# A change to a kernel

A Trainium2 kernel in raw Bass for eight cores. Each change is traced through the code before it is run; then its result is given, and at the end why.

## The inputs

From the reference program:

~~~python
kernel_name = 'mk_macaron_d1_jaxref_1024_a3c2a1'
def setup_inputs(seed: int = 0):
    np.random.seed(seed)
    _w = jnp.asarray
    def _L0_attn_setup():
        import jax, jax.numpy as jnp
        import numpy as np
        import math
        N_HEADS, D_HEAD, D_MODEL = (16, 64, 1024)
        B, S = (4, 2048)
        NEG_MASK = -100000.0
        key = jax.random.key(seed)
        ks = jax.random.split(key, 9)
        bound = math.sqrt(6.0 / (D_MODEL + D_HEAD))
        def w(k):
            return jax.random.uniform(k, (N_HEADS, D_MODEL, D_HEAD), jnp.float32, -bound, bound)
        return {'x': jax.random.normal(ks[0], (B, S, D_MODEL), jnp.float32), 'Q_w': w(ks[1]), 'Q_b': jnp.zeros((N_HEADS, D_HEAD), jnp.float32), 'K_w': w(ks[2]), 'K_b': jnp.zeros((N_HEADS, D_HEAD), jnp.float32), 'V_w': w(ks[3]), 'V_b': jnp.zeros((N_HEADS, D_HEAD), jnp.float32), 'O_w': jax.random.uniform(ks[4], (N_HEADS, D_HEAD, D_MODEL), jnp.float32, -bound, bound), 'O_b': jnp.zeros((D_MODEL,), jnp.float32)}
    _L0_attn_in = _L0_attn_setup()
    def _L0_ffn_setup():
        import jax, jax.numpy as jnp
        import numpy as np
        D_MODEL, D_FF, RANK = (1024, 4096, 256)
        B, S = (4, 4096)
        key = jax.random.key(seed)
        ks = jax.random.split(key, 7)
        return {'x': jax.random.normal(ks[0], (B, S, D_MODEL), dtype=jnp.float32), 'U1': jax.random.normal(ks[1], (D_MODEL, RANK), dtype=jnp.float32) * 0.02, 'V1': jax.random.normal(ks[2], (RANK, D_FF), dtype=jnp.float32) * 0.02, 'b1': jnp.zeros((D_FF,), dtype=jnp.float32), 'U2': jax.random.normal(ks[3], (D_FF, RANK), dtype=jnp.float32) * 0.02, 'V2': jax.random.normal(ks[4], (RANK, D_MODEL), dtype=jnp.float32) * 0.02, 'b2': jnp.zeros((D_MODEL,), dtype=jnp.float32)}
    _L0_ffn_in = _L0_ffn_setup()
    _d = {
        "L0_attn_x": _L0_attn_in["x"],
        "L0_attn_Q_w": _L0_attn_in["Q_w"],
        "L0_attn_Q_b": _L0_attn_in["Q_b"],
        "L0_attn_K_w": _L0_attn_in["K_w"],
        "L0_attn_K_b": _L0_attn_in["K_b"],
        "L0_attn_V_w": _L0_attn_in["V_w"],
        "L0_attn_V_b": _L0_attn_in["V_b"],
        "L0_attn_O_w": _L0_attn_in["O_w"],
        "L0_attn_O_b": _L0_attn_in["O_b"],
        "L0_ffn_U1": _L0_ffn_in["U1"],
        "L0_ffn_V1": _L0_ffn_in["V1"],
        "L0_ffn_b1": _L0_ffn_in["b1"],
        "L0_ffn_U2": _L0_ffn_in["U2"],
        "L0_ffn_V2": _L0_ffn_in["V2"],
        "L0_ffn_b2": _L0_ffn_in["b2"],
    }
    _x0 = _d["L0_attn_x"]
    _d["L0_attn_x"] = jax.random.normal(jax.random.fold_in(jax.random.key(seed), 1), (8, 2048, 1024), dtype=_x0.dtype)
    del _x0
    return _d
~~~

## The kernel

This version passes the check below. Parts that the changes do not touch are left out, as marked.

~~~python
import numpy as np
import ml_dtypes
import concourse.bass as bass
import concourse.mybir as mybir
from concourse.bass_utils import run_bass_kernel_spmd
F32 = mybir.dt.float32
BF16 = mybir.dt.bfloat16
AF = mybir.ActivationFunctionType
OP = mybir.AluOpType
AX = mybir.AxisListType
S = 2048
D = 1024
NM = D // 128
NP = 8
RK = 256
DF = 4096
NF = DF // 128
TC = 512
NCH = S // TC
EPS = 1e-5
KB = 1024
C_B1, C_B2, C_QB, C_KB, C_OB, NCOL = 0, 32, 40, 48, 56, 64
class Queue:
# ... lines 24 to 29 left out
    def need(self, *tokens):
        for t in tokens:
            if t is None:
                continue
            if isinstance(t, list):
                self.need(*t)
                continue
            sem, val = t
            if self.passed.get(id(sem), 0) >= val:
                continue
            self.passed[id(sem)] = val
            self.items.append(lambda e, sem=sem, val=val: e.wait_ge(sem, val))
    def do(self, fn):
        self.n += 1
        self.items.append(lambda e, fn=fn: fn(e).then_inc(self.sem, 1))
        return (self.sem, self.n)
    def run(self, fn):
        self.items.append(fn)
# ... lines 48 to 52 left out
class Landing:
    def __init__(self, nc, name):
        self.sem = nc.alloc_semaphore("d_" + name)
        self.n = 0
    def load(self, q, out, src):
        self.n += 16
        q.items.append(lambda e, out=out, src=src: e.dma_start(out, src).then_inc(self.sem, 16))
        return (self.sem, self.n)
def build_nc(debug=()):
    nc = bass.Bass("TRN2", target_bir_lowering=False, dynamic_dma_scratch_size=2048)
    def dram(name, shape, dt=F32, kind="ExternalInput"):
        return nc.dram_tensor(name, shape, dt, kind=kind).ap()
    d_x = dram("x", [NCH, 128, NM, TC])
    d_u1 = dram("u1", [2, 128, 4, RK])
    d_v1 = dram("v1", [8, 128, 2, 512])
    d_u2 = dram("u2", [8, 128, 4, RK])
    d_v2 = dram("v2", [2, 128, D])
    d_wq = dram("wq", [NP, 128, NM, 128])
    d_wk = dram("wk", [NP, 128, NM, 128])
    d_wv = dram("wv", [NP, 128, NM, 128])
    d_wo = dram("wo", [NM, 128, NP, 128])
    d_cols = dram("cols", [128, NCOL])
# ... lines 75 to 85 stand in the diff
    def region(size):
        o = pos[0]
        pos[0] += size
        assert pos[0] <= 229344, pos[0]
        return o
    def at(name, shape, dt, off):
        return nc.alloc_sbuf_tensor_at(name, [128] + shape, dt, offset=off)
    R_X, R_YB, R_AT = region(64 * KB), region(32 * KB), region(32 * KB)
    R_V, R_QK, R_PT, R_W = region(24 * KB), region(24 * KB), region(8 * KB), region(16 * KB)
    R_SQ, R_RS, R_VAR = region(8 * KB), region(4 * KB), region(4 * KB)
    R_C = region(5 * KB)
    x = at("x", [NCH, NM, TC], F32, R_X)
    yb = at("yb", [NCH, NM, TC], BF16, R_YB)
    attn = at("attn", [NCH, NP, TC], BF16, R_AT)
    sq = at("sq", [NM, TC], BF16, R_SQ)
    rstd = at("rstd", [2, TC], F32, R_RS)
    var = at("var", [2, TC], F32, R_VAR)
# ... lines 103 to 109 stand in the diff
    mask = cbf[:, 2:4, :]
    epsc = small[:, 0:1]
    b2h = small[:, 1:9]
# ... lines 113 to 121 stand in the diff
    def load_x(c, i):
        t_x[c][i] = ld_x[c][i].load(SP, x[:, c, 2 * i:2 * i + 2, :], d_x[c, :, 2 * i:2 * i + 2, :])
    t_eps = POOL.do(lambda e: e.memset(epsc, EPS))
# ... lines 125 to 132 stand in the diff
        return q.do(lambda e: e.tensor_tensor(o, a, a, OP.mult))
    def ln_sum(b, tiles, ready):
        PE.need(bank_free[b])
        t = None
        for m in range(NM):
            PE.need(ready[m // 2])
            f = lambda e, m=m: e.matmul(ps[:, b, :], ones, tiles[:, m, :], start=(m == 0), stop=(m == NM - 1))
            if m < NM - 1:
                PE.run(f)
            else:
                t = PE.do(f)
        return t
    def ln_var(slot, b1, t1, b2, t2, free):
        return ln_var2(slot, b2, t2, ln_var1(slot, b1, t1, free))
    def ln_var1(slot, b1, t1, free):
        ACT.need(t1, free)
        bank_free[b1] = ACT.do(lambda e: e.activation(rstd[:, slot, :], ps[:, b1, :], AF.Square))
        return bank_free[b1]
    def ln_var2(slot, b2, t2, t_sq):
        DVE.need(t_sq, t2)
        bank_free[b2] = DVE.do(lambda e: e.tensor_tensor(var[:, slot, :], ps[:, b2, :], rstd[:, slot, :], OP.subtract))
        return bank_free[b2]
    def ln_rstd(lo, hi, ready):
        ACT.need(ready, t_eps)
        t = ACT.do(lambda e: e.activation(var[:, lo:hi, :], var[:, lo:hi, :], AF.Ln, bias=epsc))
        ACT.need(t)
        return ACT.do(lambda e: e.activation(rstd[:, lo:hi, :], var[:, lo:hi, :], AF.Exp, scale=-0.5))
# ... lines 160 to 172 left out
        t = DVE.do(lambda e: e.tensor_tensor(F["pb"][:, c % 2, m, :], ps[:, b, :], rstd[:, 0, :], OP.mult))
        bank_free[b] = t
# ... lines 175 to 185 left out
        bank_free[b] = None
# ... lines 187 to 195 left out
    def ffn_u2(F, g):
        c, fc = divmod(g, NF)
        PE.need(F["t_gelu"][g], F["t_u2w"][fc // 4])
        t = None
        for m in range(2):
            if fc == 0:
                PE.need(bank_free[3 + m])
            f = lambda e, m=m: e.matmul(ps[:, 3 + m, :], F["u2"][:, fc, 128 * m:128 * (m + 1)],
                                        F["hb"][:, g % 4, :], start=(fc == 0), stop=(fc == NF - 1))
            if m == 0:
                PE.run(f)
# ... lines 207 to 209 left out
        if fc == NF - 1:
            DVE.need(t, F["qm_free"][c % 2])
            t0 = DVE.do(lambda e: e.tensor_scalar(F["qm"][:, c % 2, 0, :], ps[:, 3, :], 0.5, None, OP.mult))
            ACT.need(t, F["qm_free"][c % 2])
            t1 = ACT.do(lambda e: e.activation(F["qm"][:, c % 2, 1, :], ps[:, 4, :], AF.Copy, scale=0.5))
            bank_free[3], bank_free[4] = t0, t1
            F["t_qm"][c] = [t0, t1]
    def ffn_v2(F, c, m, b):
        PE.need(F["t_qm"][c], F["t_v2"], bank_free[b])
        PE.run(lambda e: e.matmul(ps[:, b, :], F["v2"][:, 0, 128 * m:128 * (m + 1)], F["qm"][:, c % 2, 0, :],
                                  start=True, stop=False))
        t = PE.do(lambda e: e.matmul(ps[:, b, :], F["v2"][:, 1, 128 * m:128 * (m + 1)], F["qm"][:, c % 2, 1, :],
# ... lines 222 to 235 stand in the diff
    v2b = at("v2b", [2, D], BF16, R_PT + 4 * KB)
    v1b = at("v1b", [8, 2, 512], BF16, R_AT)
    u2b = at("u2b", [NF, RK], BF16, R_AT + 16 * KB)
    NST = 6
    stg = at("stg", [NST, 1024], F32, R_V)
# ... lines 241 to 246 stand in the diff
    def stage(src):
        i = st_n[0] % NST
        st_n[0] += 1
        SP.need(st_free[i])
        return i, ld_st[i].load(SP, stg[:, i, :], src)
    u1_st = [stage(d_u1[i].rearrange("p c r -> p (c r)")) for i in range(2)]
# ... lines 253 to 259 stand in the diff
        w_in["u2", j] = stage(d_u2[j].rearrange("p c r -> p (c r)"))
    def cast_v1u2(j):
        i, t = w_in["v1", j]
        DVE.need(t)
        st_free[i] = F1["t_v1"][j] = DVE.do(lambda e, i=i: e.tensor_copy(
            v1b[:, j].rearrange("p a f -> p (a f)"), stg[:, i, :]))
        i, t = w_in["u2", j]
        POOL.need(t)
        st_free[i] = F1["t_u2w"][j] = POOL.do(lambda e, i=i: e.tensor_copy(
            u2b[:, 4 * j:4 * j + 4, :].rearrange("p c r -> p (c r)"), stg[:, i, :]))
# ... lines 270 to 283 stand in the diff
        u1_cast.append(DVE.do(lambda e, i=i: e.tensor_copy(
            u1b[:, 4 * i:4 * i + 4, :].rearrange("p c r -> p (c r)"), stg[:, u1_st[i][0], :])))
    PE.need(t_cb)
    for k in range(NM):
        PE.need(u1_cast[k // 4])
        f = lambda e, k=k: e.matmul(ps[:, 0, 0:RK], ones, u1b[:, k, :], start=(k == 0), stop=(k == NM - 1))
        if k < NM - 1:
            PE.run(f)
        else:
            t_cs = PE.do(f)
    ACT.need(t_eps)
    ACT.do(lambda e: e.activation(small[:, 25:26], epsc, AF.Ln))
    xb0 = yb[:, 0]
    cast0 = [ln_cast(0, 0, xb0, t_x[0][0])]
    DVE.need(t_cs)
    F1["t_u1"] = []
    for i in range(2):
        t = DVE.do(lambda e, i=i: e.tensor_tensor(
            u1b[:, 4 * i:4 * i + 4, :], stg[:, u1_st[i][0], :].rearrange("p (c r) -> p c r", c=4),
            ps[:, 0:1, 0:RK].broadcast_to([128, 4, RK]), OP.subtract))
        F1["t_u1"].append(t)
        st_free[u1_st[i][0]] = t
    bank_free[0] = t
    cast0 += [ln_cast(0, i, xb0, t_x[0][i]) for i in range(1, 4)]
    sq0 = [ln_square(ACT, i, xb0, cast0[i], None, sq) for i in range(4)]
    def pair_mm(b, lhs, tiles, i, ready):
        PE.need(ready)
        t = None
        for k in (2 * i, 2 * i + 1):
            f = lambda e, k=k: e.matmul(ps[:, b, :], lhs(k), tiles[:, k, :], start=(k == 0), stop=(k == NM - 1))
            if k < NM - 1:
                PE.run(f)
# ... lines 316 to 319 left out
    for i in range(4):
        t1 = pair_mm(5, lambda k: ones, xb0, i, cast0[i])
        if i == 3:
            t2 = pair_mm(6, lambda k: ones, sq, i, sq0[i])
        for m in range(2):
            tk[m] = pair_mm((7, 3)[m], lambda k, m=m: u1b[:, k, 128 * m:128 * (m + 1)], xb0, i, F1["t_u1"])
        if i < 3:
# ... lines 327 to 332 stand in the diff
    cast_v1u2(0)
    u1_evict(F1, 0, (7, 3), tk, t_r)
    load_v1u2(3)
    for i in range(2):
        load_x(1, i)
# ... lines 338 to 344 stand in the diff
        L.setdefault(("c", c), []).append(t)
        L.setdefault(("s", c), []).append(ln_square(DVE, i, yb[:, c], t, L.get("sq1f"), sq1))
    def ln1_stat(c, b1, b2):
        a = ln_sum(b1, yb[:, c], L["c", c])
# ... lines 349 to 371 stand in the diff
            t_yb[c] = L["y", c]
            L["rstd1_free"] = L["y", c]
    def f1_break(c, banks):
        lo = 0 if c + 1 < NCH else 1
        hi = 2 if c >= 1 else 1
        t = ln_rstd(lo, hi, [L.get(("v", c + 1)), L.get(("v2", c - 1))])
        if c >= 1:
            L["r2", c - 1] = t
        if c + 1 < NCH:
            tk = u1_chunk(F1, c + 1, banks, yb[:, c + 1], None)
            L["u1", c + 1] = tk
            u1_evict(F1, c + 1, banks, tk, t)
    L["u1", 0] = tk
    extra = {}
    def put(c, s, fn, *args):
        extra.setdefault(NF * c + s, []).append(lambda: fn(*args))
    for j in range(1, 8):
        put(0, 4 * j - 3, cast_v1u2, j)
    put(0, 1, load_v1u2, 4)
    put(0, 1, load_x, 1, 2)
    put(0, 5, load_v1u2, 5)
    put(0, 5, load_x, 1, 3)
    put(0, 9, load_v1u2, 6)
    put(0, 13, load_v1u2, 7)
    put(0, 17, load_v2)
    for i in range(4):
        put(0, 18 + i, load_x, 2, i)
        put(1, 5 + i, load_x, 3, i)
    for i, s in enumerate((18, 20, 23, 26)):
# ... lines 401 to 411 stand in the diff
            put(c, 20, ln1_stat, c + 1, 6, 7)
        put(c, 23, f1_break, c, (5, 6))
        for m in range(8):
            put(c, 26 + (3 * m) // 4, ln2_scale, c - 1, m)
    def stream(F, chunks, head=()):
        n = chunks * NF
# ... lines 418 to 423 left out
                u = g - 2
                if u % NF == 1:
                    ffn_u2(F, u - 1)
                if u % NF:
                    ffn_u2(F, u)
        assert not extra, extra.keys()
# ... lines 430 to 438 stand in the diff
    KM = [at(f"KM{i}", [S], BF16, R_QK + 12 * KB * i + 8 * KB) for i in range(2)]
    pt = at("pt", [4, 2, TC], BF16, R_PT)
    wqk = at("wqk", [2, NM, 128], BF16, R_W)
    wvb = at("wvb", [NM, 256], BF16, R_W + 4 * KB)
    wst = at("wst", [2, NM, 128], F32, R_W + 8 * KB)
    nsq_a = at("nsq_a", [4, TC], BF16, R_SQ)
    nsq_b = at("nsq_b", [4, TC], BF16, R_PT)
    LR = [at("LR0", [TC], F32, R_RS + 2 * KB), at("LR1", [TC], F32, R_VAR + 2 * KB)]
    ld_w = [Landing(nc, f"w{i}") for i in range(2)]
    w_stage_free = [None, None]
    t_w = {}
    wq_free = [None, None]
    wv_free = [None]
# ... lines 452 to 460 left out
        ab_n[0] += 1
        return 6 + ab_n[0] % 2
    def side_bank():
        return 6 + (ab_n[0] + 1) % 2
    def w_load(i, src, free=None):
        SP.need(w_stage_free[i], free)
# ... lines 467 to 493 stand in the diff
        PE.need(t_w["qk"[which], p], t_yb[ch], bank_free[b])
        t = None
        for k in range(NM):
            f = lambda e, k=k: e.matmul(ps[:, b, :], wqk[:, which, k, :], yb[:, ch, k, :],
                                        start=(k == 0), stop=(k == NM - 1))
            if k < NM - 1:
                PE.run(f)
                yield 1
            else:
                t = PE.do(f)
        if ch == NCH - 1:
            wq_free[which] = t
        n = nsq_n[0] % 4
        nsq_n[0] += 1
# ... lines 508 to 513 stand in the diff
                r = slice(64 * h, 64 * h + 64)
                toks.append(DVE.do(lambda e, r=r, h=h: e.tensor_scalar(
                    QZ[s][r, h, csl], ps[r, b, :], cols[r, C_QB + p:C_QB + p + 1], None, OP.add)))
        elif q is ACT:
            toks.append(ACT.do(lambda e: e.activation(
                KM[s][:, csl], ps[:, b, :], AF.Identity, bias=cols[:, C_KB + p:C_KB + p + 1])))
        else:
            toks.append(DVE.do(lambda e: e.tensor_scalar(
                KM[s][:, csl], ps[:, b, :], cols[:, C_KB + p:C_KB + p + 1], None, OP.add)))
        bank_free[b] = toks[-1]
        t_QK.setdefault(p, []).extend(toks)
        DVE.need(toks, nsq_free[n])
        if which == 0:
            for h in range(2):
                r = slice(64 * h, 64 * h + 64)
                tn = DVE.do(lambda e, r=r, h=h: e.tensor_tensor(
                    nsq[r, n, :], QZ[s][r, h, csl], QZ[s][r, h, csl], OP.mult))
        else:
            tn = DVE.do(lambda e: e.tensor_tensor(nsq[:, n, :], KM[s][:, csl], KM[s][:, csl], OP.mult))
        L["n", p, which, ch] = (n, tn)
        yield 1
    def norm(p, which, ch):
        n, tn = L["n", p, which, ch]
# ... lines 537 to 544 left out
        bank_free[b] = t
# ... lines 546 to 570 left out
        bank_free[b] = t
        t_nb[p] = t
        yield 1
    def v_proj(gr, kt0):
        b = main_bank()
        PE.need(t_w["v", gr], t_yb[kt0 // 4], bank_free[b])
        for kt in (kt0, kt0 + 1):
            o = 256 * (kt - kt0)
            for k in range(NM):
                f = lambda e, k=k, kt=kt, o=o: e.matmul(
                    ps[:, b, o:o + 256], yb[:, kt // 4, k, 128 * (kt % 4):128 * (kt % 4 + 1)],
                    wvb[:, k, :], start=(k == 0), stop=(k == NM - 1))
                if k < NM - 1:
                    PE.run(f)
                    if k % 2:
                        yield 1
                else:
                    t = PE.do(f)
                    if kt == kt0:
                        yield 1
        DVE.need(t, vslot_free[gr % 2], t_vb[0])
        dst = V[gr % 2][:, kt0:kt0 + 2, :, :].rearrange("p t a (h d) -> p (t a) h d", h=3)[:, :, 0:3:2, :]
        td = DVE.do(lambda e: e.tensor_tensor(
            dst, ps[:, b, :].rearrange("p (a h d) -> p a h d", a=4, h=2),
            vbr[:, :].rearrange("p (a h d) -> p a h d", a=4, h=2), OP.add))
        t_V[gr, kt0] = t_V[gr, kt0 + 1] = td
        bank_free[b] = td
        if kt0 == 14:
            wv_free[0] = t
        yield 1
    def norm_mid(p, main, which):
        u = 0
        for _ in main:
            yield 1
            u += 1
            if u == 4:
                for w, ch in which:
                    yield from norm(p, w, ch)
    def go(gen):
        for _ in gen:
            pass
# ... lines 612 to 630 stand in the diff
        ld_vb.load(SP, vbr[:, 0:256], d_vb[0:1, 256 * gr:256 * (gr + 1)].partition_broadcast(128))
# ... lines 632 to 638 stand in the diff
            r = slice(64 - 64 * h, 128 - 64 * h)
            POOL.need(POOL.drained())
            t_z.append(POOL.do(lambda e, h=h, r=r: e.memset(QZ[i][r, h, :], 0.0)))
        POOL.need(POOL.drained())
    def first_loads():
        w_stage_free[0] = w_stage_free[1] = L["sq1f"]
        for w in range(2):
            wqk_load(0, w)
# ... lines 647 to 663 stand in the diff
    stream(F1, NCH)
    qk_free[1] = t_z[:2]
    POOL.need(F1["t_u2"][127], F1["t_gelu"][127])
    q_zeros(0)
# ... lines 668 to 691 stand in the diff
    L["vbuse", 0] = t_V[0, 15]
    go(bound_out(0))
    qk_free[0] = t_z[2:]
    ORDER = [(0, 0), (1, 0), (0, 1), (1, 1), (2, 0), (2, 1), (3, 0), (3, 1)]
    ORDER7 = [(0, 0), (0, 1), (1, 0), (1, 1), (2, 0), (2, 1), (3, 0), (3, 1)]
    steps = []
    for p in range(NP):
        for it, (c, h) in enumerate(ORDER7 if p == NP - 1 else ORDER):
            n = 2 * c + 2
            for r in range(n):
                steps.append((p, c, h, r, n, 8 * p + it))
    t_s, t_e, t_av = {}, {}, {}
    LR_free = [L["rstd1_free"], L["rstd1_free"]]
# ... lines 705 to 707 left out
    def tile_cols(c, kt):
        return max(0, 128 * (kt - 4 * c))
    def qk_step(i):
        p, c, h, r, n, it = steps[i]
# ... lines 712 to 714 left out
        PE.need(t_e.get(i - 2), t_QK[p])
# ... lines 716 to 718 left out
        for j in range(2):
            kt = 2 * r + j
# ... lines 721 to 731 left out
        t_e[i] = ACT.do(lambda e: e.activation(
            pt[:, i % 4, :, lo:TC], ps[:, 2 * sl:2 * sl + 2, lo:TC], AF.Exp,
            bias=nbias[:, 2 * (p % 2) + h:2 * (p % 2) + h + 1], scale=0.125))
# ... lines 735 to 743 left out
    def av_step(i):
        p, c, h, r, n, it = steps[i]
        gr, pr = p // 2, p % 2
# ... lines 747 to 751 left out
        for j in range(2):
            kt = 2 * r + j
# ... lines 754 to 761 left out
        t_av[i] = t
# ... lines 763 to 772 left out
        def multiply():
            DVE.need(tn, t_sc)
            td = DVE.do(lambda e: e.tensor_tensor(attn[vr, c, p, :], ps[vr, b, :], LR[q][vr, :], OP.mult))
            bank_free[b] = td
            LR_free[q] = td
            t_at[p, c, h] = td
        later.setdefault(i + LAG + 1, []).append(invert)
        later.setdefault(i + LAG + 2, []).append(multiply)
        if i + 1 == len(steps) or steps[i + 1][0] != p:
            if p % 2:
                vslot_free[gr % 2] = [t]
    def window(p):
        gr = p // 2 + 1
        new = p % 2 == 0 and gr < 4
        more = p + 2 < NP
        mains = [(lambda w=w, ch=ch: qk_proj(p + 1, w, ch)) for w in range(2) for ch in range(4)]
        if gr < 4:
            mains += [(lambda kt=kt: v_proj(gr, kt)) for kt in range(8 * (p % 2), 8 * (p % 2) + 8, 2)]
        nm = [(lambda w=w, ch=ch: norm(p + 1, w, ch)) for w in range(2) for ch in range(4)]
        def last_norm():
            yield from nm[7]()
            bound(p + 1)
        side, after = {}, {}
        for n, at_main in enumerate((1, 2, 4, 5, 6, 7, 8) if gr < 4 else (1, 2, 3, 4, 5, 6, 7)):
            side[at_main] = nm[n]
# ... lines 798 to 807 stand in the diff
                    wv_load(gr, j)
            after[-1] = new_v
            after[1] = lambda: [wv_cast(gr, j) for j in range(2)]
        if more:
            after[4] = lambda: wqk_load(p + 2, 0)
# ... lines 813 to 823 stand in the diff
            u = 0
            for _ in mk():
                yield 1
                u += 1
                if u == 4 and n in side:
                    yield from side[n]()
            if n in after:
                after[n]()
        if gr == 4:
            yield 1
            yield from last_norm()
# ... lines 835 to 842 stand in the diff
    wos = at("wos", [3, NP, 128], F32, R_V)
    xb3 = [at("xb3a", [NM, TC], BF16, R_QK + 12 * KB), at("xb3b", [NM, TC], BF16, R_V)]
    u1c = at("u1c", [NM, RK], BF16, R_QK + 20 * KB)
    pb2 = at("pb2", [2, 2, TC], BF16, R_V + 8 * KB)
    v1c = at("v1c", [8, 2, 512], BF16, R_YB)
    u2c = at("u2c", [NF, RK], BF16, R_YB + 16 * KB)
    v2c = at("v2c", [2, D], BF16, R_V + 12 * KB)
# ... lines 850 to 856 stand in the diff
    def wo_load(m):
        SP.need(wos_free[m % 3], vslot_free[0])
        L["wo", m] = ld_wo[m % 3].load(SP, wos[:, m % 3], d_wo[m])
    def wo_cast(m, q):
        q.need(L["wo", m], wq_free, wv_free[0])
        wos_free[m % 3] = t_wo[m] = q.do(lambda e: e.tensor_copy(wo[:, m], wos[:, m % 3]))
    def o_proj(c, m, b=None):
        b = main_bank() if b is None else b
        PE.need(t_wo[m], bank_free[b])
        t = None
        for k in range(NP):
            PE.need([t_at[k, c, h] for h in range(2)])
            f = lambda e, k=k: e.matmul(ps[:, b, :], wo[:, m, k, :], attn[:, c, k, :],
                                        start=(k == 0), stop=(k == NP - 1))
            if k < NP - 1:
                PE.run(f)
                yield 1
# ... lines 874 to 877 left out
        t = DVE.do(lambda e: e.scalar_tensor_tensor(
            x[:, c, m, :], ps[:, b, :], cols[:, C_OB + m:C_OB + m + 1], x[:, c, m, :], OP.add, OP.add))
        bank_free[b] = t
        t_x2[c][m] = t
# ... lines 882 to 899 left out
    def window7():
# ... lines 901 to 906 left out
        b1 = main_bank()
        t1 = ln_sum(b1, xb3[0], L["c3", 0])
        for m in range(NM):
            yield 1
        t1 = ln_var1(0, b1, t1, None)
        for m in range(2, 4):
            yield from o_proj(1, m)
        b2 = main_bank()
# ... lines 915 to 942 left out
    win, acc, want = None, 0, 0
# ... lines 944 to 950 left out
    for i in range(len(steps) + LAG + 3):
        if i < len(steps):
            p, c, h, r, n, it = steps[i]
            k = i - 40 * p
            if k == 0:
                if win is not None:
                    pull(10 ** 6)
                if p == NP - 1:
                    L["ybend"] = wq_free
                    L["qk6"] = qk_free[1]
                    L["xb3f", 0] = qk_free[1]
                    L["xb3f", 1] = wos_free
                win = window(p) if p < NP - 1 else window7()
                acc = 0
            if (p, k) in hooks:
# ... lines 966 to 974 stand in the diff
                want = 0 if k < 9 else (k - 8) * 7.0
        for fn in later.pop(i, []):
            fn()
        tight = False
        if LAG <= i < len(steps) + LAG:
            j = i - LAG
            tight = steps[j][3] == 0 and j > 0 and steps[j - 1][4] == 2 and i < len(steps)
        if tight:
            pull(want)
        if LAG <= i < len(steps) + LAG:
            av_step(i - LAG)
        if i < len(steps) and not tight:
            pull(want)
    pull(10 ** 6)
    ob = [6, 7, 0, 1, 2, 3]
    F2["t_v2"] = None
    SP.need(t_av[len(steps) - 1], t_at[7, 3, 1])
    F2["t_v2"] = ld_sc[3].load(SP, v2c[:, :, :], s_v2)
    F2["qm_free"] = [[t_av[len(steps) - 1]], [t_av[len(steps) - 1]]]
    for b in range(4):
        bank_free[b] = t_e[len(steps) - 1 - (1 if (len(steps) - 1) % 2 != b // 2 else 0)]
    for g in range(-4, 0):
        F2["t_u2"][g] = t_av[len(steps) - 1]
    F2["pb_free"][1] = wos_free
# ... lines 999 to 1004 stand in the diff
        ld_out.load(SP, d_out[c, :, m, :], x[:, c, m, :])
    def f2_stat(c, b1, b2):
        a = ln_sum(b1, xb3[c % 2], L["c3", c])
        b = ln_sum(b2, sq, L["s3", c])
        L["sq3f"] = b
        L["v3", c] = ln_var(0, b1, a, b2, b, F2["rstd0_free"])
    def f2_break(c):
        t = ln_rstd(0, 1, L["v3", c + 1])
        tk = u1_chunk(F2, c + 1, (6, 7), xb3[(c + 1) % 2], None)
        L["xb3f", (c + 1) % 2] = tk
        u1_evict(F2, c + 1, (6, 7), tk, t)
    extra = {}
    for c in range(NCH):
        if c >= 1:
            for m in range(8):
                put(c, 4 + m, out_tile, c - 1, m, (7, 5, 6)[m % 3])
        if c + 1 < NCH:
            if c >= 1:
                for i in range(4):
# ... lines 1024 to 1029 stand in the diff
    SP.need((ld_out.sem, ld_out.n))
    with nc.Block() as blk:
        blk.sync(SP.play)
        blk.tensor(PE.play)
        blk.scalar(ACT.play)
        blk.vector(DVE.play)
        blk.gpsimd(POOL.play)
    return nc
def host_inputs(inputs):
    f = lambda n: np.asarray(inputs["L0_" + n])
    x = f("attn_x")
    def proj(w):
        w = w.transpose(1, 0, 2).reshape(NM, 128, NP, 128)
        return np.ascontiguousarray(w.transpose(2, 1, 0, 3))
    cols = np.zeros((128, NCOL), np.float32)
    for off, v in ((C_B1, f("ffn_b1")), (C_B2, f("ffn_b2")), (C_QB, f("attn_Q_b")), (C_KB, f("attn_K_b")),
                   (C_OB, f("attn_O_b"))):
        v = v.reshape(-1, 128).T
        cols[:, off:off + v.shape[1]] = v
    cbf = np.zeros((128, 4, 128), np.float32)
    cbf[:, 0] = 1.0 / D
    cbf[0:64, 1, 0:64] = 1.0
    cbf[64:128, 1, 64:128] = 1.0
    cbf[:, 2] = cbf[:, 3] = np.triu(np.ones((128, 128), np.float32))
    cf = np.zeros((128, 2, 128), np.float32)
    cf[0, 0, :] = -0.125
    cf[64, 1, :] = -0.125
    c = np.ascontiguousarray
    common = dict(
        u1=c(f("ffn_U1").reshape(2, 4, 128, RK).transpose(0, 2, 1, 3)),
        v1=c(f("ffn_V1").reshape(2, 128, 8, 512).transpose(2, 1, 0, 3)),
        u2=c(f("ffn_U2").reshape(8, 4, 128, RK).transpose(0, 2, 1, 3)),
        v2=c(f("ffn_V2").reshape(2, 128, D)),
# ... lines 1063 to 1069 stand in the diff
    nc = build_nc()
    res = run_bass_kernel_spmd(nc, in_maps, core_ids=list(range(8)))
    out = np.empty((8, S, D), np.float32)
    for b in range(8):
        out[b] = res.results[b]["out"].transpose(0, 3, 2, 1).reshape(S, D)
    return out
~~~

## The check

Each version is built for the chip and then run in the instruction-level simulator with its race detector on. The run must end, and the outputs must be finite and agree with the reference within bounds. A version can fail by a data race, a semaphore race, a deadlock, NaN or inf, wrong values, a read of memory that it has not written, or a refusal by the build. The simulator fills memory that was never written with NaN and refuses most reads of bytes that still belong to an earlier tile.

## Change 1, to the kernel above

~~~diff
--- before.py
+++ after.py
@@ -75,11 +75,13 @@
     d_vb = dram("vb", [1, D])
     d_cb = dram("cbf", [128, 4, 128], BF16)
     d_cf = dram("cf", [128, 2, 128])
+    d_of = dram("of", [128, 128])
     d_out = dram("out", [NCH, 128, NM, TC], kind="ExternalOutput")
     s_v1 = dram("sv1", [128, 8, 2, 512], BF16, "Internal")
     s_u2 = dram("su2", [128, NF, RK], BF16, "Internal")
     s_u1 = dram("su1", [128, NM, RK], BF16, "Internal")
     s_v2 = dram("sv2", [128, 2, D], BF16, "Internal")
+    s_mu = dram("smu", [NCH, TC], F32, "Internal")
     dbg = {n: dram("dbg_" + n, [NCH, 128, NM, TC], kind="ExternalOutput") for n in debug}
     PE, ACT, DVE, POOL, SP = (Queue(nc, n) for n in ("pe", "act", "dve", "pool", "sp"))
     pos = [2176]
@@ -103,7 +105,8 @@
     cbf = at("cb", [4, 128], BF16, R_C)
     sel = at("cfs", [2, 128], F32, R_C + KB)
     cols = at("cols", [NCOL], F32, R_C + 2 * KB)
-    small = at("small", [32], F32, R_C + 2 * KB + 256)
+    small = at("small", [40], F32, R_C + 2 * KB + 256)
+    onef = at("onef", [128], F32, R_C + 2 * KB + 448)
     vbr = at("vbr", [512], F32, R_C + 3 * KB)
     ones = cbf[:, 0, :]
     blk2 = cbf[:, 1, :]
@@ -113,9 +116,12 @@
     nmax = small[:, 9:17]
     ucol = small[:, 17:21]
     nbias = small[:, 21:25]
+    b2c = small[:, 26:34]
+    mb2 = small[:, 34:35]
+    rmc = small[:, 35:37]
     ps = nc.alloc_psum_tensor("ps", [128, 8, 512], F32)
     bank_free = {b: None for b in range(8)}
-    ld_cb, ld_cf, ld_cols, ld_vb = (Landing(nc, n) for n in ("cb", "cf", "cols", "vb"))
+    ld_cb, ld_cf, ld_of, ld_cols, ld_vb = (Landing(nc, n) for n in ("cb", "cf", "of", "cols", "vb"))
     t_cb = ld_cb.load(SP, cbf[:, :, :], d_cb)
     ld_x = [[Landing(nc, f"x{c}{i}") for i in range(4)] for c in range(NCH)]
     t_x = [[None] * 4 for _ in range(NCH)]
@@ -125,8 +131,8 @@
     def ln_cast(c, i, xb, x_ready, free=None, q=DVE):
         q.need(x_ready, free)
         return q.do(lambda e: e.tensor_copy(xb[:, 2 * i:2 * i + 2, :], x[:, c, 2 * i:2 * i + 2, :]))
-    def ln_square(q, i, xb, ready, free, buf):
-        o, a = buf[:, 2 * i:2 * i + 2, :], xb[:, 2 * i:2 * i + 2, :]
+    def ln_square(q, i, src, ready, free, buf):
+        o, a = buf[:, 2 * i:2 * i + 2, :], src[:, 2 * i:2 * i + 2, :]
         q.need(ready, free)
         if q is ACT:
             return q.do(lambda e: e.activation(o, a, AF.Square))
@@ -222,14 +228,14 @@
                                      start=False, stop=True))
         if m == NM - 1:
             F["qm_free"][c % 2] = t
-        DVE.need(t, t_b2h)
+        DVE.need(t, F["t_b2"], F["t_xin"][c, m])
         t = DVE.do(lambda e: e.scalar_tensor_tensor(
-            x[:, c, m, :], ps[:, b, :], b2h[:, m:m + 1], x[:, c, m, :], OP.add, OP.add))
+            x[:, c, m, :], ps[:, b, :], F["b2"][:, m:m + 1], x[:, c, m, :], OP.add, OP.add))
         bank_free[b] = t
         return t
     def new_ffn(**kw):
         F = dict(t_pb={}, t_gelu={}, t_u2={}, t_qm={}, pb_free=[None, None], qm_free=[None, None],
-                 rstd0_free=None)
+                 rstd0_free=None, t_xin={})
         F.update(kw)
         return F
     u1b = at("u1b", [NM, RK], BF16, R_PT)
@@ -241,6 +247,9 @@
     hb = at("hb", [4, TC], BF16, R_QK)
     pb = at("pb", [2, 2, TC], BF16, R_QK + 4 * KB)
     qm = at("qm", [2, 2, TC], BF16, R_QK + 8 * KB)
+    mu = at("mu", [2, TC], F32, R_QK + 20 * KB)
+    v2r = at("v2r", [2, D], BF16, R_W)
+    rmb = at("rmb", [2, 128], BF16, R_V + 23 * KB)
     ld_st = [Landing(nc, f"st{i}") for i in range(NST)]
     st_free = [None] * NST
     st_n = [0]
@@ -253,7 +262,8 @@
     for i in range(4):
         load_x(0, i)
     t_cols = ld_cols.load(SP, cols[:, :], d_cols)
-    F1 = new_ffn(u1=u1b, v1=v1b, u2=u2b, v2=v2b, hb=hb, pb=pb, qm=qm, t_v1=[None] * 8, t_u2w=[None] * 8)
+    t_of = ld_of.load(SP, onef[:, :], d_of)
+    F1 = new_ffn(b2=b2c, u1=u1b, v1=v1b, u2=u2b, v2=v2b, hb=hb, pb=pb, qm=qm, t_v1=[None] * 8, t_u2w=[None] * 8)
     w_in = {}
     def load_v1u2(j):
         w_in["v1", j] = stage(d_v1[j].rearrange("p a f -> p (a f)"))
@@ -270,14 +280,33 @@
     def load_v2():
         for r in range(2):
             w_in["v2", r] = stage(d_v2[r])
-    def cast_v2():
-        F1["t_v2"] = []
+    def center_v2():
+        F1["t_v2"], F1["t_v2r"] = [], []
         for r in range(2):
-            i, t = w_in["v2", r]
+            i, t_ld = w_in["v2", r]
+            POOL.need(t_ld)
+            F1["t_v2r"].append(POOL.do(lambda e, i=i, r=r: e.tensor_copy(v2r[:, r, :], stg[:, i, :])))
+            DVE.need(t_ld)
+            t = DVE.do(lambda e, i=i, r=r: e.tensor_reduce(rmc[:, r:r + 1], stg[:, i, :], AX.X, OP.add))
             DVE.need(t)
-            t = DVE.do(lambda e, i=i, r=r: e.tensor_copy(v2b[:, r, :], stg[:, i, :]))
-            st_free[i] = t
+            t = DVE.do(lambda e, r=r: e.tensor_scalar(rmc[:, r:r + 1], rmc[:, r:r + 1], 1.0 / D, None, OP.mult))
+            DVE.need(t, st_free[5])
+            t = DVE.do(lambda e, i=i, r=r: e.tensor_scalar(
+                v2b[:, r, :], stg[:, i, :], rmc[:, r:r + 1], None, OP.subtract))
             F1["t_v2"].append(t)
+            st_free[i] = [t, F1["t_v2r"][r]]
+            t = DVE.do(lambda e, r=r: e.tensor_copy(rmb[:, r, :], rmc[:, r:r + 1].broadcast_to([128, 128])))
+            F1["t_v2"].append(t)
+    def center_b2():
+        DVE.need(t_b2h)
+        t = DVE.do(lambda e: e.tensor_reduce(small[:, 37:38], b2h, AX.X, OP.add))
+        PE.need(t, t_of, bank_free[6])
+        t = PE.do(lambda e: e.matmul(ps[:, 6, 0:1], onef[:, :], small[:, 37:38], start=True, stop=True))
+        DVE.need(t)
+        t = DVE.do(lambda e: e.tensor_copy(mb2, ps[:, 6, 0:1]))
+        bank_free[6] = t
+        DVE.need(t)
+        F1["t_b2"] = DVE.do(lambda e: e.tensor_scalar(b2c, b2h, mb2, None, OP.subtract))
     u1_cast = []
     for i in range(2):
         DVE.need(u1_st[i][1])
@@ -327,6 +356,14 @@
             pair_mm(6, lambda k: ones, sq, i, sq0[i])
     sq_free = t2
     t_r = ln_rstd(0, 1, ln_var(0, 5, t1, 6, t2, None))
+    t_mu = {}
+    ld_mu = Landing(nc, "mu")
+    def keep_mean(c, b, tok):
+        DVE.need(tok, L.get(("mud", c - 2)))
+        t_mu[c] = DVE.do(lambda e: e.tensor_copy(mu[:, c % 2, :], ps[:, b, :]))
+        bank_free[b] = [bank_free[b], t_mu[c]]
+    L = {"sqf": sq_free, ("c", 0): cast0}
+    keep_mean(0, 5, t1)
     ACT.do(lambda e: e.activation(small[:, 25:26], epsc, AF.Gelu_apprx_tanh))
     for j in range(3):
         load_v1u2(j)
@@ -338,7 +375,6 @@
     DVE.need(t_cols)
     t_b2h = DVE.do(lambda e: e.tensor_scalar(b2h, cols[:, C_B2:C_B2 + 8], 0.5, None, OP.mult))
     t_yb = [None] * NCH
-    L = {"sqf": sq_free}
     sq1 = at("sq1", [NM, TC], BF16, R_W + 8 * KB)
     def ln1_prep(c, i):
         t = ln_cast(c, i, yb[:, c], t_x[c][i])
@@ -349,23 +385,33 @@
         b = ln_sum(b2, sq1, L["s", c])
         L["sq1f"] = b
         L["v", c] = ln_var(0, b1, a, b2, b, F1["rstd0_free"])
+        keep_mean(c, b1, a)
+    def x_center(c, m):
+        POOL.need(t_mu[c], L["c", c][m // 2])
+        F1["t_xin"][c, m] = POOL.do(lambda e: e.tensor_tensor(
+            x[:, c, m, :], x[:, c, m, :], mu[:, c % 2, :], OP.subtract))
+    def mean_out(c, b):
+        PE.need(F1["t_qm"][c], F1["t_v2"], bank_free[b])
+        PE.run(lambda e: e.matmul(ps[:, b, :], rmb[:, 0, :], qm[:, c % 2, 0, :], start=True, stop=False))
+        t = PE.do(lambda e: e.matmul(ps[:, b, :], rmb[:, 1, :], qm[:, c % 2, 1, :], start=False, stop=True))
+        F1["qm_free"][c % 2] = t
+        DVE.need(t, F1["t_b2"], [F1["t_xin"][c, m] for m in range(NM)])
+        t = DVE.do(lambda e: e.scalar_tensor_tensor(
+            mu[0:1, c % 2, :], ps[0:1, b, :], mb2[0:1, :], mu[0:1, c % 2, :], OP.add, OP.add))
+        bank_free[b] = t
+        SP.need(t)
+        L["mud", c] = ld_mu.load(SP, s_mu[c:c + 1, :], mu[0:1, c % 2, :])
     def ln2_tile(c, m, b):
         t = ffn_v2(F1, c, m, b)
         if m % 2:
-            i = m // 2
-            q = POOL if c == NCH - 1 else DVE
-            t = ln_cast(c, i, yb[:, c], t, L.get(("u1", c)), q)
-            L.setdefault(("c2", c), []).append(t)
             q = ACT if c == NCH - 1 else POOL
-            L.setdefault(("s2", c), []).append(ln_square(q, i, yb[:, c], t, L["sqf"], sq))
-    def ln2_stat(c, b1, b2):
-        a = ln_sum(b1, yb[:, c], L["c2", c])
-        b = ln_sum(b2, sq, L["s2", c])
-        L["sqf"] = b
-        L["xbf", c] = a
-        L["v2", c] = ln_var(1, b1, a, b2, b, L.get("rstd1_free"))
+            L.setdefault(("s2", c), []).append(ln_square(q, m // 2, x[:, c], t, L["sqf"], sq))
+    def ln2_stat(c, b):
+        L["sqf"] = t = ln_sum(b, sq, L["s2", c])
+        DVE.need(t, L.get("rstd1_free"))
+        bank_free[b] = L["v2", c] = DVE.do(lambda e: e.tensor_copy(var[:, 1, :], ps[:, b, :]))
     def ln2_scale(c, m, q=DVE):
-        q.need(L["r2", c], L["xbf", c], L["s2", c])
+        q.need(L["r2", c], L["u1", c])
         t = q.do(lambda e: e.tensor_tensor(yb[:, c, m, :], x[:, c, m, :], rstd[:, 1, :], OP.mult))
         L.setdefault(("y", c), []).append(t)
         if m == NM - 1:
@@ -401,11 +447,18 @@
         put(0, s, ln1_prep, 1, i)
     put(0, 28, ln1_stat, 1, 5, 6)
     put(0, 29, f1_break, 0, (7, 5))
-    put(0, 31, cast_v2)
+    put(0, 3, center_b2)
+    put(0, 31, center_v2)
+    for m in range(NM):
+        put(0, 4 + 3 * m, x_center, 0, m)
+        put(1, 14 + m, x_center, 1, m)
+        put(1, 24 + m, x_center, 2, m)
+        put(2, 22 + m, x_center, 3, m)
     for c in range(1, NCH):
         for m in range(8):
             put(c, 3 + (3 * m) // 2, ln2_tile, c - 1, m, (7, 5, 6)[m % 3])
-        put(c, 17, ln2_stat, c - 1, 7, 5)
+        put(c, 15, mean_out, c - 1, 6)
+        put(c, 17, ln2_stat, c - 1, 7)
         if c + 1 < NCH:
             for i in range(4):
                 put(c, 14 + i, ln1_prep, c + 1, i)
@@ -430,9 +483,9 @@
     ld_sc = [Landing(nc, f"sc{i}") for i in range(4)]
     t_sc = []
     def keep_weights():
-        SP.need(F1["t_v1"], F1["t_u2w"], F1["t_u1"], F1["t_v2"])
+        SP.need(F1["t_v1"], F1["t_u2w"], F1["t_u1"], F1["t_v2r"])
         t_sc.extend([ld_sc[0].load(SP, s_v1, v1b[:, :, :, :]), ld_sc[1].load(SP, s_u2, u2b[:, :, :]),
-                     ld_sc[2].load(SP, s_u1, u1b[:, :, :]), ld_sc[3].load(SP, s_v2, v2b[:, :, :])])
+                     ld_sc[2].load(SP, s_u1, u1b[:, :, :]), ld_sc[3].load(SP, s_v2, v2r[:, :, :])])
     put(1, 9, keep_weights)
     V = [at(f"V{i}", [16, 2, 192], BF16, R_V + 12 * KB * i) for i in range(2)]
     QZ = [at(f"QZ{i}", [2, S], BF16, R_QK + 12 * KB * i) for i in range(2)]
@@ -467,27 +520,8 @@
         return ld_w[i].load(SP, wst[:, i], src)
     def w_cast(i, t_ld, dst, free):
         POOL.need(t_ld, free)
-        return POOL.do(lambda e: e.tensor_copy(dst, wst[:, i]))
-    def w_center(pieces):
-        b = side_bank()
-        out = []
-        for n, (i, t_cast, dst) in enumerate(pieces):
-            PE.need(t_cast, bank_free[b])
-            for k in range(NM):
-                f = lambda e, k=k, n=n, dst=dst: e.matmul(ps[:, b, 128 * n:128 * n + 128], ones, dst[:, k, :],
-                                                          start=(k == 0), stop=(k == NM - 1))
-                if k < NM - 1:
-                    PE.run(f)
-                else:
-                    t = PE.do(f)
-        DVE.need(t)
-        for n, (i, t_cast, dst) in enumerate(pieces):
-            t = DVE.do(lambda e, n=n, i=i, dst=dst: e.tensor_tensor(
-                dst, wst[:, i], ps[:, b:b + 1, 128 * n:128 * n + 128].broadcast_to([128, NM, 128]), OP.subtract))
-            w_stage_free[i] = t
-            out.append(t)
-        bank_free[b] = t
-        return out
+        w_stage_free[i] = POOL.do(lambda e: e.tensor_copy(dst, wst[:, i]))
+        return w_stage_free[i]
     def qk_proj(p, which, ch, q=DVE):
         s = (p + 1) % 2
         b = main_bank()
@@ -508,6 +542,8 @@
         nsq = nsq_b if p == 0 else nsq_a
         csl = slice(TC * ch, TC * (ch + 1))
         q.need(t, qk_free[s], t_cols)
+        if p == 0 and which == 1:
+            q.need(L["mud", 2 if ch < 2 else 3])
         toks = []
         if which == 0:
             for h in range(2):
@@ -612,19 +648,12 @@
     def wqk_load(p, which):
         L["wl", p, which] = w_load(which, (d_wq if which == 0 else d_wk)[p])
     def wqk_cast(p, which):
-        L["wc", p, which] = w_cast(which, L["wl", p, which], wqk[:, which], wq_free[which])
-    def wqk_center(p):
-        t_w["q", p], t_w["k", p] = w_center([(w, L["wc", p, w], wqk[:, w]) for w in range(2)])
-        yield 1
-        yield 1
+        t_w["qk"[which], p] = w_cast(which, L["wl", p, which], wqk[:, which], wq_free[which])
     def wv_load(gr, j):
         L["vl", gr, j] = w_load(j, d_wv[2 * gr + j])
     def wv_cast(gr, j):
-        L["vc", gr, j] = w_cast(j, L["vl", gr, j], wvb[:, :, 128 * j:128 * (j + 1)], wv_free[0])
-    def wv_center(gr):
-        t_w["v", gr] = w_center([(j, L["vc", gr, j], wvb[:, :, 128 * j:128 * (j + 1)]) for j in range(2)])
-        yield 1
-        yield 1
+        t_w.setdefault(("v", gr), []).append(
+            w_cast(j, L["vl", gr, j], wvb[:, :, 128 * j:128 * (j + 1)], wv_free[0]))
     t_vb = [None]
     def vb_load(gr):
         SP.need(L.get(("vbuse", gr - 1)))
@@ -632,7 +661,7 @@
         t_vb[0] = ld_vb.load(SP, vbr[:, 256:512], d_vb[0:1, 256 * gr:256 * (gr + 1)].partition_broadcast(128))
     t_one, t_z = [], []
     def v_ones(i):
-        POOL.need(st_free)
+        POOL.need(st_free, L.get(("rmb", i)))
         t_one.append(POOL.do(lambda e: e.memset(V[i][:, :, :, 64:128], 1.0)))
     def q_zeros(i):
         for h in range(2):
@@ -647,17 +676,14 @@
         vb_load(0)
     t_cf = []
     put(1, 20, v_ones, 0)
-    put(2, 18, v_ones, 1)
     put(2, 20, q_zeros, 1)
     put(3, 1, first_loads)
     put(3, 1, lambda: t_cf.append(ld_cf.load(SP, sel[:, :, :], d_cf)))
     for w in range(2):
         put(3, 6 + w, wqk_cast, 0, w)
-    put(3, 14, lambda: go(wqk_center(0)))
     for j in range(2):
-        put(3, 14, wv_load, 0, j)
-        put(3, 20, wv_cast, 0, j)
-    put(3, 22, lambda: go(wv_center(0)))
+        put(3, 10, wv_load, 0, j)
+        put(3, 17, wv_cast, 0, j)
     put(3, 23, lambda: [go(v_proj(0, kt)) for kt in (0, 2)])
     put(3, 24, lambda: [wqk_load(1, w) for w in range(2)])
     vslot_free = [t_one, t_one]
@@ -668,24 +694,29 @@
     go(qk_proj(0, 0, 0))
     for m in range(NM):
         ln2_tile(3, m, (5, 3, 4, 0, 1, 2)[m % 6])
-    for kt in (4, 6, 8):
+    mean_out(3, 5)
+    L["rmb", 1] = F1["qm_free"][1]
+    for kt in (4, 6):
         go(v_proj(0, kt))
-    a = ln_sum(5, yb[:, 3], L["c2", 3])
-    b = ln_sum(3, sq, L["s2", 3])
-    L["xbf", 3] = a
-    L["sqf"] = b
-    L["v2", 3] = ln_var(1, 5, a, 3, b, L.get("rstd1_free"))
-    L["r2", 3] = ln_rstd(1, 2, L["v2", 3])
     go(qk_proj(0, 1, 0, ACT))
+    L["sqf"] = t = ln_sum(3, sq, L["s2", 3])
+    ACT.need(t, t_eps, L["rstd1_free"])
+    bank_free[3] = t = ACT.do(lambda e: e.activation(var[:, 1, :], ps[:, 3, :], AF.Ln, bias=epsc))
+    ACT.need(t)
+    L["r2", 3] = ACT.do(lambda e: e.activation(rstd[:, 1, :], var[:, 1, :], AF.Exp, scale=-0.5))
     go(norm_mid(0, qk_proj(0, 0, 1), [(0, 0)]))
     for m in range(NM):
         ln2_scale(3, m, POOL if m % 2 else DVE)
     go(norm_mid(0, qk_proj(0, 1, 1, ACT), [(1, 0)]))
     go(norm_mid(0, qk_proj(0, 0, 2), [(0, 1)]))
     go(norm_mid(0, qk_proj(0, 1, 2, ACT), [(1, 1)]))
-    go(norm_mid(0, v_proj(0, 10), [(0, 2)]))
+    go(norm_mid(0, v_proj(0, 8), [(0, 2)]))
+    go(v_proj(0, 10))
     go(norm_mid(0, qk_proj(0, 0, 3), [(1, 2)]))
+    wqk_cast(1, 0)
     go(qk_proj(0, 1, 3, ACT))
+    wqk_cast(1, 1)
+    v_ones(1)
     go(norm_mid(0, v_proj(0, 12), [(0, 3)]))
     go(norm_mid(0, v_proj(0, 14), [(1, 3)]))
     bound(0)
@@ -798,10 +829,7 @@
         if gr < 4:
             side[9] = last_norm
             side[10] = lambda: bound_out(p + 1)
-            if more:
-                side[11] = lambda: wqk_center(p + 2)
         if new:
-            side[3] = lambda: wv_center(gr)
             def new_v():
                 vb_load(gr)
                 for j in range(2):
@@ -813,11 +841,6 @@
             after[6] = lambda: wqk_cast(p + 2, 0)
             after[8] = lambda: wqk_load(p + 2, 1)
             after[10] = lambda: wqk_cast(p + 2, 1)
-        if p == 0:
-            for w in range(2):
-                wqk_cast(1, w)
-            yield 0
-            yield from wqk_center(1)
         if -1 in after:
             after[-1]()
         for n, mk in enumerate(mains):
@@ -835,8 +858,6 @@
             yield 1
             yield 1
             yield from bound_out(p + 1)
-            if more:
-                yield from wqk_center(p + 2)
         elif p % 2:
             L["vbuse", gr] = t_V[gr, 15]
     wo = at("wo", [NM, NP, 128], BF16, R_W)
@@ -850,7 +871,7 @@
     qm2 = at("qm2", [2, 2, TC], BF16, R_V + 16 * KB)
     hb2 = at("hb2", [4, TC], BF16, R_PT)
     ld_wo = [Landing(nc, f"wo{i}") for i in range(3)]
-    F2 = new_ffn(u1=u1c, v1=v1c, u2=u2c, v2=v2c, hb=hb2, pb=pb2, qm=qm2)
+    F2 = new_ffn(b2=b2h, t_b2=t_b2h, u1=u1c, v1=v1c, u2=u2c, v2=v2c, hb=hb2, pb=pb2, qm=qm2)
     t_wo = [None] * NM
     t_x2 = [[None] * NM for _ in range(NCH)]
     wos_free = [None] * 3
@@ -966,9 +987,9 @@
                 hooks[p, k]()
             qk_step(i)
             if p == 0:
-                want = (1 if k == 0 else 0 if k < 4 else (k - 3) * 115 / 36)
+                want = 0 if k < 4 else (k - 3) * 108 / 36
             elif p < NP - 2:
-                want = (k + 1) * (96 + 9 + 2 + (2 if p % 2 == 0 else 0)) / 39.5
+                want = (k + 1) * (96 + 9) / 39.5
             elif p == NP - 2:
                 want = (k + 1) * 78 / 39.5
             else:
@@ -999,6 +1020,16 @@
     for m in range(NM):
         go(o_proj(3, m, ob[m % 6]))
     ld_out = Landing(nc, "out")
+    mu2 = at("mu2", [2, TC], F32, R_V + 20 * KB)
+    ld_mu2 = [Landing(nc, f"mu2{i}") for i in range(2)]
+    t_mu2 = {}
+    def mean_load(c):
+        SP.need(L["mud", 3], t_av[len(steps) - 1], [F2["t_xin"][c - 2, m] for m in range(NM)] if c >= 2 else None)
+        t_mu2[c] = ld_mu2[c % 2].load(SP, mu2[:, c % 2, :], s_mu[c:c + 1, :].partition_broadcast(128))
+    def mean_in(c, m):
+        POOL.need(t_mu2[c], L["c3", c][m // 2], t_x2[c][m])
+        F2["t_xin"][c, m] = POOL.do(lambda e: e.tensor_tensor(
+            x[:, c, m, :], x[:, c, m, :], mu2[:, c % 2, :], OP.add))
     def out_tile(c, m, b):
         t = ffn_v2(F2, c, m, b)
         SP.need(t)
@@ -1024,6 +1055,9 @@
                     put(c, 8 + 2 * i, ln3_prep, c + 1, i)
             put(c, 18, f2_stat, c + 1, 5, 6)
             put(c, 21, f2_break, c)
+        put(c, 0, mean_load, c)
+        for m in range(8):
+            put(c, 20 + m, mean_in, c, m)
     stream(F2, NCH)
     for m in range(NM):
         out_tile(3, m, (5, 6, 7)[m % 3])
@@ -1063,7 +1097,7 @@
         wq=proj(f("attn_Q_w")), wk=proj(f("attn_K_w")), wv=proj(f("attn_V_w")),
         wo=c(f("attn_O_w").reshape(NP, 128, NM, 128).transpose(2, 1, 0, 3)),
         cols=cols, vb=c(f("attn_V_b").reshape(1, D)),
-        cbf=cbf.astype(ml_dtypes.bfloat16), cf=cf)
+        cbf=cbf.astype(ml_dtypes.bfloat16), cf=cf, of=np.full((128, 128), 1.0 / D, np.float32))
     return [dict(common, x=c(x[b].reshape(NCH, TC, NM, 128).transpose(0, 3, 2, 1))) for b in range(8)]
 def kernel(**inputs):
     in_maps = host_inputs(inputs)
~~~

### Trace

1. Hunks in order.
   - New DRAM `of` and `smu`; `small` grows to 40 columns; new `onef`, `b2c`, `mb2`, `rmc`, `ld_of`.
   - `ln_square` takes any source. `ffn_v2` waits for `F["t_b2"]` and `F["t_xin"]`.
   - New `mu` (R_QK+20K), `v2r` (R_W), `rmb` (R_V+23K).
   - `center_v2` and `center_b2` replace `cast_v2`.
   - `keep_mean`, `x_center` and `mean_out` are added, with one Landing `ld_mu`. `ln2_stat` loses its mean; `ln2_scale` waits for `u1`.
   - New schedule puts; `keep_weights` saves `v2r`.
   - Weight centering is removed, so casts become the final tokens.
   - `qk_proj` waits for `mud`; `v_ones(1)` moves after the stream; the tail is reordered.
   - F2 gets `b2h`, `mu2`, `mean_load` and `mean_in`; the host adds `of`.

2. Constants. `small` spans 160 B from 2K+256 and ends at 2K+416. `onef` spans 512 B from 2K+448 and ends at 2K+960, below `vbr` at 3K. Columns 26:34, 34, 35:37 and 37 are distinct, and the dummy ACT write is column 25. `center_b2` multiplies `onef` (1/D) by row sums, which gives the mean on every partition. It waits for `t_of` and the old reader of bank 6. Closed.

3. Does `keep_mean` read bank b on DVE while ACT squares the same bank? The Trainium skill's PSUM page says even two reads by different engines collide. `ln_var2` has `DVE.need(t_sq, t2)` earlier on DVE, and `t_sq` is the Square's completion. `keep_mean` is emitted after `ln_var` at both calls, so the reads are ordered. `bank_free[b]` then carries both tokens.

4. Is `t_xin` always set before `ffn_v2` looks it up? Chunk 0 is centered at steps 4 to 25 of chunk 0, chunk 1 at (1,14..21), chunk 2 at (1,24..31), and chunk 3 at (2,22..29). `ln2_tile(c-1)` starts at (c,3). Means come from `ln1_stat` at (0,28), (1,20) and (2,20), earlier each time. `x_center` waits for the cast that reads the same x columns. Closed.

5. `mu` slots. `keep_mean(2)` at (1,20) waits for `("mud",0)`, set at (1,15); `keep_mean(3)` at (2,20) waits for `("mud",1)`, set at (2,15). `mean_out` waits for all eight `x_center` tokens before its in-place write. PE reads of `qm` renew `qm_free`. Closed.

6. `rmb` lies in stage slot 5 (R_V+20K to 24K). Twenty stages run through six slots; slot 5 is last used by u2[7], cast at (0,25). `DVE.need(t, st_free[5])` in `center_v2` at (0,31) precedes the `rmb` writes. `V1` overlaps `rmb`, and `v_ones(1)` waits for `L["rmb", 1]`, the last `mean_out` matmul. Closed.

7. `v2r` occupies R_W to R_W+4K, exactly the bytes of `wqk`. Its DMA to `s_v2` is issued at (1,9); `wqk_cast(0,w)` writes on POOL at (3,6) and (3,7) with `POOL.need(t_ld, free)`, where free starts as None. Is the DMA's read ordered before? No printed line makes POOL wait for `t_sc[3]`. However, `t_ld` is a later full-partition load on the same SP queue, and both transfers use 128 partitions, so sixteen engines. The Trainium skill's DMA page says a later descriptor's completion on one queue of one engine guarantees that earlier ones finished reading, though not writing. Here the earlier access is a read. The hazard is thus excused on the chip; a detector that counts only explicit semaphores could still object. It stays a possible data race.

8. `KM1` lies on `mu` (R_QK+20K, 4K). For p=0, s=1, `qk_proj` adds `q.need(L["mud", 2 if ch < 2 else 3])`. Chunks 0 and 1 cover slot 0, chunks 2 and 3 cover slot 1. The bytes are assigned correctly, so the question is whether those waits mean what they say.

9. `ld_mu` is one semaphore: the four stores give tokens 16, 32, 48, 64. Which stores can be in flight together?
   - Store 0 is waited for by DVE at (1,20), before `mean_out(1)` lets SP issue store 1.
   - Store 1 is waited for at (2,20), before store 2 at (3,15).
   - Store 2 has no such follower: there is no `keep_mean(4)`. After the stream come `qk_proj(0, 0, 0)` with which=0, then `ln2_tile(3, ...)`, then `mean_out(3,5)`. Its SP wait is only the DVE token t, after which store 3 is issued.
   - The first wait for 48 is in `qk_proj(0, 1, 0, ACT)`, emitted afterwards, on ACT; nothing before store 3 waits for it.

10. So `ld_mu >= 48` can be met by increments of store 2 or of store 3, from a base of 32. Each store is a one-partition source row. The Trainium skill's DMA page says the HWDGE sequencer writes the unused engines' 16−k increments at once, and warns that two DMAs in flight on one semaphore can let an earlier threshold pass early. If store 2 adds 16−k first and store 3 adds its own, 48 can be reached while store 2 still reads `mu[0:1, 0, :]`; ACT then overwrites it as `KM1`. Could same-queue order rescue the count? That page says completion is not FIFO per issuing engine, and immediate increments are not tied to data. Not closed: a wait that different increments can meet.

11. Remaining places.
   - `wqk_cast(1,w)` follows the last p=0 projection, so `wq_free[w]` is set; its stage loads at (3,24) wait for the (3,17) casts.
   - `t_w["v", gr]` is a list, which `need` flattens; both casts are emitted before the `v_proj` that uses them.
   - Weight centering may go because `x_center`, `center_v2` and `center_b2` together make `yb` mean-free after LN2.
   - `ln2_scale` overwriting `yb` waits for `u1`, whose matmuls follow the ones sums on PE.
   - `mu2` (R_V+20K to 24K) lies clear of `wos`, `xb3b`, `pb2`, `v2c` and `qm2`; `mean_load` waits for the last `t_av` and for `mud` 3 at 64, the full total, and uses two semaphores.
   - Added operands on POOL are all SBUF.

12. Weighing. Arithmetic, space and bank order close. Two DMA matters remain: the `v2r` reuse in step 7, met earlier but excused by read order on the same queue, and the shared `ld_mu` in steps 9 and 10, where stores 2 and 3 are unordered and the intermediate value 48 is waited on. The second holds on every schedule as a missing order, so a semaphore race is forecast, with a data race on `v2r`/`wqk` the next likeliest.

Verdict before the run: it fails with a semaphore race (chance of passing: 24 in 100).

### Result

The version failed with a semaphore race.

~~~text
SemaphoreRace: Activation (I-5837) waits for semaphore $132 d_mu >= 48, which can be met by SP (I-174) (incremented it to 48) and also by SP (I-180) (incremented it to 64): on hardware the wait may pass after either.
~~~

## Trying a fix

Steps 9 and 10 found this: SP I-174 (to 48) is store 2, SP I-180 (to 64) store 3, and Activation I-5837 the first KM1 wait on d_mu. Each mu slot needs its own semaphore and `mean_load` both totals. Step 7's open v2r reuse gets its explicit wait.

~~~diff
--- before.py
+++ after.py
@@ -358,5 +358,5 @@
     t_r = ln_rstd(0, 1, ln_var(0, 5, t1, 6, t2, None))
     t_mu = {}
-    ld_mu = Landing(nc, "mu")
+    ld_mu = [Landing(nc, f"mus{i}") for i in range(2)]
     def keep_mean(c, b, tok):
         DVE.need(tok, L.get(("mud", c - 2)))
@@ -401,5 +401,5 @@
         bank_free[b] = t
         SP.need(t)
-        L["mud", c] = ld_mu.load(SP, s_mu[c:c + 1, :], mu[0:1, c % 2, :])
+        L["mud", c] = ld_mu[c % 2].load(SP, s_mu[c:c + 1, :], mu[0:1, c % 2, :])
     def ln2_tile(c, m, b):
         t = ffn_v2(F1, c, m, b)
@@ -671,4 +671,5 @@
         POOL.need(POOL.drained())
     def first_loads():
+        POOL.need(t_sc[3])
         w_stage_free[0] = w_stage_free[1] = L["sq1f"]
         for w in range(2):
@@ -1025,5 +1026,6 @@
     t_mu2 = {}
     def mean_load(c):
-        SP.need(L["mud", 3], t_av[len(steps) - 1], [F2["t_xin"][c - 2, m] for m in range(NM)] if c >= 2 else None)
+        SP.need(L["mud", 2], L["mud", 3], t_av[len(steps) - 1],
+                [F2["t_xin"][c - 2, m] for m in range(NM)] if c >= 2 else None)
         t_mu2[c] = ld_mu2[c % 2].load(SP, mu2[:, c % 2, :], s_mu[c:c + 1, :].partition_broadcast(128))
     def mean_in(c, m):
~~~

Stores 0 and 2 count on one semaphore, 1 and 3 on the other. DVE waits for 16 in `keep_mean` before the slot's second store can be issued, so 32 needs both stores of that slot alone. `mean_load` waits for 32 on each. The Pool wait precedes the first `wqk` cast, and the reload on `ld_sc[3]` comes after attention. One more semaphore is used. The main risk is another fault that the race hid, such as a data race in the reordered tail. Chance of passing: 77 in 100.

The patched version passed the check.

The run confirms that two semaphores, one for each `mu` slot, remove the reported race; the patched version was not run on a chip. This is a cure: 32 on slot 0's semaphore needs both of its stores. It gives up one semaphore. `POOL.need(t_sc[3])` may add more order than required. `SP.need(L.get(("mud", c - 1)))` in `mean_out` would be another cure by the same rule, not run, at the price of the overlap of stores 2 and 3.

## Why change 1 failed

The deciding rule is from the Trainium skill's DMA page: two DMAs in flight on one semaphore let an earlier threshold pass early, and only a full count shows that the data has landed.

Before the change no mean was stored and no `mu` lay under `KM1`, so these lines needed no such wait. In the change, the `keep_mean` waits protect stores 0 and 1 only. An increment that a wait did not count is safe when it is ordered after the wait or after the increments that the wait counted; store 3's is ordered after neither ACT's wait for 48 nor store 2's completion.

By that rule a chip could be harmed too: store 2 may still be reading `mu` while ACT overwrites it (not run).

The trace in hindsight. The forecast was right. Steps 9 and 10 decided it: the base of 32, stores 2 and 3 with no order between their completions, and the wait for 48 on ACT.

Step 7 is not settled by the patched version's pass. The message names only `d_mu`, and the patched version adds a Pool wait for the `v2r` store, so its pass does not show whether the check would object without that wait.

Step 5's "Closed" covers the slots and not the count; step 9 takes the count up.

Step 10 asks whether same-queue order could rescue the count and finds nothing that would; the message shows that the checker does not accept it either.

To carry over. When several DMAs share one counting semaphore and a consumer waits for less than the final total, check that each DMA beyond the count waited for is issued only after a wait, on any engine that it is ordered behind, for that count. Otherwise add that wait, or give each buffer slot its own semaphore and check the same order among the DMAs of one slot.
